# A change to a kernel

A Trainium2 kernel in raw Bass. Each change is traced through the code before it is run; then its result is given, and at the end why.

## The inputs

From the reference program:

~~~python
kernel_name = 'mk_gnn_preln_d2_gnn_r16_4a58ac'
~~~

The reference program's inputs, by name, type and shape:

~~~text
x: float32 [5000, 64]
src: int32 [165000]
dst: int32 [165000]
edge_attr_64: float32 [165000, 64]
edge_weight: float32 [165000]
L0_gnn_encW: float32 [64, 64]
L0_gnn_encb: float32 [64]
L0_gnn_eencW: float32 [64, 64]
L0_gnn_eencb: float32 [64]
L0_gnn_convW1: float32 [4, 64, 128]
L0_gnn_convb1: float32 [4, 128]
L0_gnn_convLnG: float32 [4, 128]
L0_gnn_convLnB: float32 [4, 128]
L0_gnn_convW2: float32 [4, 128, 64]
L0_gnn_convb2: float32 [4, 64]
L0_gnn_t: float32 [4]
L0_gnn_normG: float32 [4, 64]
L0_gnn_normB: float32 [4, 64]
L0_gnn_linW: float32 [64, 64]
L0_gnn_linb: float32 [64]
~~~

## The kernel

This version passes the check below. Parts that the changes do not touch are left out, as marked.

~~~python
from contextlib import ExitStack
import concourse.bass as bass
from concourse import mybir
F32 = mybir.dt.float32
BF16 = mybir.dt.bfloat16
I32 = mybir.dt.int32
ALU = mybir.AluOpType
ACT = mybir.ActivationFunctionType
AX_X = mybir.AxisListType.X
P = 128
N, D, E, L = 5000, 64, 165000, 4
D2 = 2 * D
NT = N // 125
NPAD = P * NT
K = 12
W = P * K
NW = 54
HALF = NW * W
EPAD = 2 * HALF
GT = 4
NG = K // GT
GC = GT * P
B_REAL = E - HALF - (NW - 1) * W
B_PARTS = B_REAL // K
# ... lines 25 to 36 left out
ACCS = 8
# ... lines 38 to 40 left out
class Chain:
    def __init__(self, eng, sem, base=0):
        self.eng, self.sem, self.base, self.n = eng, sem, base, 0
    def __call__(self, ins):
        self.n += 1
        ins.then_inc(self.sem, 1)
        self.eng.wait_ge(self.sem, self.base + self.n)
def gnn(nc, x, src, dst, edge_attr, edge_weight, encW, encb, eencW, eencb, W1, b1, lnG, lnB, W2, b2,
        t, normG, normB, linW, linb, out):
    def dram(name, shape, dt=F32):
        return nc.dram_tensor(name, shape, dt).ap()
    src_flat = dram("src_flat", [EPAD])
    wgt_flat = dram("wgt_flat", [EPAD])
    dst_tab = dram("dst_tab", [TILES + 1, CTILE])
    run_pen = dram("run_pen", [EPAD + 16], BF16)
    cnt_tab = dram("cnt_tab", [NPAD])
# ... lines 57 to 62 stand in the diff
        def sb(name, shape, dt=F32, ctx=whole):
            return ctx.enter_context(nc.sbuf_tensor(name, shape, dt))[tuple([slice(None)] * len(shape))]
        def sem(name):
            return whole.enter_context(nc.semaphore(name))
        ident = sb("ident", [P, P])
        ones = sb("ones", [P, P])
        attrW = sb("attrW", [P, P])
# ... lines 70 to 76 left out
        h_cur = sb("h_cur", [P, NT, D])
# ... lines 78 to 90 left out
        ps = [whole.enter_context(nc.psum_tensor(f"ps{i}", [P, 512], F32))[:, :] for i in range(8)]
        with ExitStack() as c:
# ... lines 93 to 110 left out
            before = sb("before", [P, NT], F32, c)
# ... lines 112 to 127 left out
            cleared, pool_made, id_made = sem("cleared"), sem("pool_made"), sem("id_made")
            in_dst, in_src, in_wgt, in_par, in_x, in_enc, in_bfirst = (
                sem(f"in_{n}") for n in ("dst", "src", "wgt", "par", "x", "enc", "bfirst"))
            in_prev, tdiag_ok, in_cnt, in_cpen = (sem(n) for n in ("in_prev", "tdiag_ok", "in_cnt", "in_cpen"))
            assert TILES == 3 * 512
            out_tabs, out_dst, out_pen, out_cnt = (
                sem(f"out_{n}") for n in ("tabs", "dst", "pen", "cnt"))
            dst_f, src_f, pen_f, tlast_ps, bcnt_ok, bcnt_ps, tiles_ok, cnt_ok = (
                sem(f"has_{n}") for n in ("dstf", "srcf", "penf", "tlastps", "bcnt", "bcntps", "tiles", "cnt"))
            tlast_sb, xnT_ps, xnT_sb, enc_ps, enc_sb = (
                sem(f"has_{n}") for n in ("tlastsb", "xnTps", "xnTsb", "encps", "encsb"))
            g_cleared, norm_v, norm_a, norm_g = (sem(n) for n in ("g_cleared", "norm_v", "norm_a", "norm_g"))
            RG = 2
            in_rows = [sem(f"in_rows{i}") for i in range(RG)]
            set_step = sem("set_step")
            node_ok, signs_ok = sem("node_ok"), sem("signs_ok")
            N_CLEAR = 6
            SIGNED = range(17, NT)
            with nc.Block() as block:
                @block.sync
                def _(sp):
                    real = (P - 1) * FLAT
                    for n, (dest, flat, done, pads, count) in enumerate((
# ... lines 151 to 155 left out
                        if n == 0:
                            sp.wait_ge(g_cleared, 1)
                            sp.dma_start(h_cur[0:N // NT, :, :].rearrange("p t d -> p (t d)"),
                                         x.rearrange("(p t) d -> p (t d)", t=NT)).then_inc(in_x, 16)
# ... lines 160 to 175 left out
                    sp.dma_start(cpen_b[:, :], run_pen[HALF:HALF + 1].unsqueeze(0)).then_inc(in_cpen, 16)
                    for k in range(NC_CHUNK):
                        sp.wait_ge(enc_sb, k + 1)
                        sp.dma_start(h_tab.rearrange("(p t) d -> p t d", t=NT)[:, k * CT:(k + 1) * CT, :],
                                     h_cur[:, k * CT:(k + 1) * CT, :]).then_inc(out_tabs, 16)
                    sp.wait_ge(cnt_ok, 1)
                    sp.dma_start(cnt_tab.rearrange("(p t) -> p t", t=NT), cnt_r[:, :]).then_inc(out_cnt, 16)
                    sp.wait_ge(out_cnt, 16)
# ... lines 184 to 186 left out
                    sp.wait_ge(out_tabs, 16 * (1 + 2 + ACCS + NC_CHUNK))
                @block.gpsimd
                def _(g):
                    g.iota(node_i[:, :], [[1, NT]], 0, NT).then_inc(pool_made, 1)
                    g.iota(win_i[:, :], [[W, NW]], HALF, 0).then_inc(pool_made, 1)
                    g.dma_start(b_first_i[:, :], dst[HALF:HALF + 1].partition_broadcast(P)).then_inc(in_bfirst, 16)
                    g.memset(h_cur[:, :, :], 0.0).then_inc(g_cleared, 1)
# ... lines 194 to 221 left out
                def _(a):
                    a.wait_ge(cleared, N_CLEAR)
                    a.dma_start(attrW[0:D, 0:D], eencW).then_inc(in_par, 16)
                    a.dma_start(attrW[D:D2, D:D2], eencW).then_inc(in_par, 16)
# ... lines 226 to 235 left out
                    for dest, v in ((nGs, normG), (nBs, normB)):
                        a.dma_start(dest[:, 0:L - 1, :].rearrange("p l d -> p (l d)"),
                                    v[1:L, :].rearrange("l d -> (l d)").partition_broadcast(P)).then_inc(in_par, 16)
                        a.dma_start(dest[:, L - 1, :], v[0, :].partition_broadcast(P)).then_inc(in_par, 16)
# ... lines 240 to 254 left out
                    for k in range(NC_CHUNK):
                        for half in range(2):
# ... lines 257 to 259 left out
                            a.activation(xnT[:, half, :], ps[4 + half][0:D, :], ACT.Relu).then_inc(xnT_sb, 1)
                    a.wait_ge(in_par, 16 * 17)
                @block.tensor
                def _(pe):
# ... lines 264 to 288 left out
                    pe.matmul(ps[0][:, 0:1], ones[:, :], b_cnt[:, :], start=True, stop=True).then_inc(bcnt_ps, 1)
                @block.vector
                def _(v):
# ... lines 292 to 304 left out
                    v.tensor_tensor(tdiag[:, :, :], ends.broadcast_to([P, CPART, P]),
                                    ident.unsqueeze(1).broadcast_to([P, CPART, P]), ALU.mult).then_inc(tdiag_ok, 1)
                    for i in range(3):
                        v.wait_ge(tlast_ps, i + 1)
                        v.tensor_copy(tlast_b[:, i * 512:(i + 1) * 512], ps[1 + i][:, :]).then_inc(tlast_sb, 1)
# ... lines 310 to 314 left out
                    for n in range(SIGNED[0]):
                        link(v.tensor_scalar(junk[:, :], tlast_b[:, :], node[:, n:n + 1], None, ALU.is_le, ALU.add,
                                             accum_out=cnt_t[:, n:n + 1]))
                        if n == 0:
                            v.wait_ge(in_x, 16)
# ... lines 320 to 357 left out
                    v.wait_ge(in_cpen, 16)
# ... lines 359 to 377 left out
                    link(v.tensor_scalar(cnt_t[:, :], cnt_t[:, :], float(ZROW), None, ALU.add))
                    link(v.tensor_copy(last_idx[:, :], cnt_t[:, :]))
        with ExitStack() as c:
# ... lines 381 to 386 stand in the diff
            u = [sb(f"u{i}", [P, W], F32, c) for i in range(2)]
            lg = [sb(f"lg{i}", [P, W], F32, c) for i in range(2)]
            runmax = sb("runmax", [P, W], F32, c)
            segmax = sb("segmax", [P, W], F32, c)
            ex = sb("ex", [P, W + 1], F32, c)
            uex = sb("uex", [P, W], F32, c)
            den = [sb(f"den{i}", [P, W], F32, c) for i in range(2)]
            num = [sb(f"num{i}", [P, W], F32, c) for i in range(2)]
            st_all = sb("st_all", [P, 2, 2, K, D2], F32, c)
# ... lines 396 to 423 left out
            xg_in = [[sem(f"xg_in{i}_{gr}") for gr in range(NG)] for i in range(2)]
            ea_in, idx_in, rp_in, st_out = (
                [sem(f"{n}{i}") for i in range(2)] for n in ("ea_in", "idx_in", "rp_in", "st_out"))
            z_ps, u_ok, l_ok, diff_ok, ex_ok, max_ok, sums_ok, back_ps, back_sb = (
                sem(n) for n in ("z_ps", "u_ok", "l_ok", "diff_ok", "ex_ok", "max_ok", "sums_ok", "back_ps", "back_sb"))
            dve_step, node_step, centre_step, den_ok, tcur_ok, gather_go = (
                sem(n) for n in ("dve_step", "node_step", "centre_step", "den_ok", "tcur_ok", "gather_go"))
            carry_ok, prow_ps, pold_in, pdiff_ok, pexp_ok, pnew_ok, patched = (
                sem(n) for n in ("carry_ok", "prow_ps", "pold_in", "pdiff_ok", "pexp_ok", "pnew_ok", "patched"))
            dn_in = [sem(f"dn_in{i}") for i in range(MC)]
            hin_ok, hinT_ps, hinT_sb, y_ps, ysum_ok, yroot_ok, y_ok, yT_ps, zT_sb, o_ps = (
                sem(n) for n in ("hin_ok", "hinT_ps", "hinT_sb", "y_ps", "ysum_ok", "yroot_ok", "y_ok", "yT_ps", "zT_sb",
                                 "o_ps"))
# ... lines 437 to 442 stand in the diff
            with nc.Block() as block:
# ... lines 444 to 457 stand in the diff
                        for h in range(2):
                            sp.dma_start(rp[b][h * D:(h + 1) * D, :], run_pen[bass.ds(h * HALF + w * W, W + 1)]
                                         .partition_broadcast(D)).then_inc(rp_in[b], 16)
                    sums_v = sums[0:EPAD, :].rearrange("(h w p k) c -> h w p (k c)", h=2, w=NW, p=P)
                    def store(g, w, b):
                        sp.wait_ge(back_sb, BU * (g + 1) + BS0)
# ... lines 464 to 494 stand in the diff
                        sp.dma_start(sums[bass.ds(last, 1), :], pnew.rearrange("p a d -> p (a d)")).then_inc(patched, 16)
# ... lines 496 to 506 stand in the diff
                    def window(g, i, l, b):
                        g_.wait_ge(idx_in[b], 32 * (l * PAIRS + i + 1))
                        g_.sem_inc(gather_go, 1)
                        for k in range(K):
                            if k % GT == 0:
                                g_.wait_ge(z_ps, NG * g + k // GT + 1 - NG * 2 + Z0)
                                g_.sem_inc(gather_go, 1)
                            for h in range(2):
                                g_.indirect_dma_start(xg[b][:, k, h, :], None, h_tab[:, :], bass.IndirectOffsetOnAxis(
                                    ap=idx[b][:, h, k:k + 1], axis=0)).then_inc(xg_in[b][k // GT], 16)
                    g_.sem_inc(ha_ok, 1)
                    with g_.Fori(0, L) as l:
                        g_.wait_ge(tab_out, 16 * MC * l + 16)
                        g_.sem_inc(gather_go, 1)
# ... lines 521 to 523 left out
                        g_.wait_ge(patched, 16 * (l + 1))
                        g_.sem_inc(gather_go, 1)
                        for t_ in range(NT):
                            g_.indirect_dma_start(dn[:, t_, :], None, sums[:, :], bass.IndirectOffsetOnAxis(
                                ap=last_idx[:, t_:t_ + 1], axis=0)).then_inc(dn_in[t_ // MT], 16)
                        for k in range(MC):
                            cs = slice(k * MT, (k + 1) * MT)
                            g_.wait_ge(hn_ok, MC * l + k + 1)
                            g_.sem_inc(gather_go, 1)
                            g_.tensor_tensor(h_cur[:, cs, :], h_cur[:, cs, :],
                                             ncur[:, 0:1, :].broadcast_to([P, MT, D]), ALU.mult
                                             ).then_inc(gain_ok, 1)
                            g_.wait_ge(gain_ok, MC * l + k + 1)
                            g_.sem_inc(gather_go, 1)
                            g_.tensor_tensor(h_cur[:, cs, :], h_cur[:, cs, :],
                                             ncur[:, 1:2, :].broadcast_to([P, MT, D]), ALU.add
                                             ).then_inc(ha_ok, 1)
                @block.tensor
# ... lines 542 to 549 stand in the diff
                                for h in range(2):
                                    ins = pe.matmul(ps[6 + (NG * b + gr) % 2][h * D:(h + 1) * D, j * P:(j + 1) * P],
                                                    ea[b][:, h, gr * GT + j, :], ident[:, :], start=True, stop=True)
                            ins.then_inc(at_ps, 1)
# ... lines 554 to 560 stand in the diff
                                                xg[b][:, gr * GT + j, :, :].rearrange("p h d -> p (h d)"), ident[:, :],
                                                start=False, stop=True, skip_group_check=True)
                            ins.then_inc(z_ps, 1)
                    def back(g, b):
                        for r in range(BU):
                            gr, s_ = r % NG, r // NG
                            if r == 0:
                                pe.wait_ge(den_ok, g + 1)
                            if r == NG:
                                pe.wait_ge(sums_ok, g + 1 + S0)
                            pe.wait_ge(back_sb, BU * g + r + 1 - 3 + BS0)
                            sum_v = (den, num)[s_][b].rearrange("c (p k) -> c k p", k=K)
                            for j in range(GT):
# ... lines 574 to 588 stand in the diff
                        pe.wait_ge(back_sb, BU * (g0 + NW) + BS0)
                        for j in range(4):
                            ins = pe.matmul(ps[3][0:1, j * P:(j + 1) * P], carry[:, j:j + 1], ident[:, :],
                                            start=True, stop=True)
                        ins.then_inc(prow_ps, 1)
                        pe.wait_ge(u_ok, NG * (g0 + NW) + U0)
                        base = MC * l
                        for k in range(MC + 1):
                            if k < MC:
                                pe.wait_ge(hin_ok, base + k + 1)
                                for j in range(MT):
                                    dest = ps[0][0:D, j * P:(j + 1) * P]
                                    pe.matmul(dest, h_cur[:, k * MT + j, :], ident[:, :], start=True, stop=False)
                                    ins = pe.matmul(dest, hin[:, j, :], ident[:, :], start=False, stop=True)
                                ins.then_inc(hinT_ps, 1)
                            if k:
                                pe.wait_ge(y_ok, base + k)
                                for j in range(MT):
                                    ins = pe.transpose(ps[3][:, j * P:(j + 1) * P], y[:, j, :], ident[:, :])
                                ins.then_inc(yT_ps, 1)
                            if k < MC:
                                pe.wait_ge(hinT_sb, base + k + 1)
                                for j in range(MT):
                                    ins = pe.matmul(ps[6 + k % 2][:, j * P:(j + 1) * P],
                                                    hinT[:, j * P:(j + 1) * P], W1c[:, :], start=True, stop=True)
                                ins.then_inc(y_ps, 1)
                            if k:
                                pe.wait_ge(zT_sb, base + k)
                                if k > 1:
                                    pe.wait_ge(x_ok, base + k - 1)
                                for j in range(MT):
# ... lines 620 to 625 stand in the diff
                    a.sem_inc(at_sb, A0)
                    a.sem_inc(l_ok, L0)
# ... lines 628 to 638 stand in the diff
                        for gr in range(NG):
                            a.wait_ge(z_ps, NG * g + gr + 1 + Z0)
                            a.activation(u[b].rearrange("c (p k) -> c k p", k=K)[:, gr * GT:(gr + 1) * GT, :],
                                         ps[gr].rearrange("c (k p) -> c k p", p=P), ACT.Relu, bias=attrB[:, 0:1]
                                         ).then_inc(u_ok, 1)
                        a.wait_ge(u_ok, NG * (g + 1) + U0)
                        a.activation(lg[b][:, :], u[b][:, :], ACT.Identity, bias=tcur[:, 1:2], scale=tcur[:, 0:1]
                                     ).then_inc(l_ok, 1)
                    def empty(g, i, l, b):
                        a.wait_ge(st_out[b], 32 * (l * PAIRS + i) + 32)
                        for r in range(BU):
                            gr, s_ = r % NG, r // NG
                            a.wait_ge(back_ps, BU * g + r + 1 + BP0)
                            a.activation(st[b].rearrange("p h k c -> p k h c")[:, gr * GT:(gr + 1) * GT, :,
                                                                               s_ * D:(s_ + 1) * D],
                                         ps[3 + r % 3].rearrange("p (k h c) -> p k h c", k=GT, h=2), ACT.Copy
                                         ).then_inc(back_sb, 1)
# ... lines 656 to 674 stand in the diff
                        a.wait_ge(pdiff_ok, l + 1)
                        a.activation(pdiff[:, :, :], pdiff[:, :, :], ACT.Exp, scale=-1.0).then_inc(pexp_ok, 1)
                        base = MC * l
                        for k in range(MC + 3):
                            if k < MC:
                                a.wait_ge(hinT_ps, base + k + 1)
                                a.activation(hinT[0:D, :], ps[0][0:D, :], ACT.Copy).then_inc(hinT_sb, 1)
                            if 0 < k <= MC:
# ... lines 683 to 685 left out
                                a.activation(zT[:, :], ps[3][:, :], ACT.Relu, scale=lncur[:, 0:1], bias=lncur[:, 1:2]
# ... lines 687 to 703 left out
                                a.activation(xroot[:, k % 2, :], xroot[:, k % 2, :], ACT.Sqrt, scale=1.0 / D, bias=ln_eps[:, 0:1]
                                             ).then_inc(xroot_ok, 1)
                            if k > 2:
# ... lines 707 to 712 stand in the diff
                    v.sem_inc(sums_ok, S0)
                    STEPS = 6
                    def window(g, w, i, l, b):
                        link = Chain(v, dve_step, g * STEPS)
                        v.wait_ge(l_ok, g + 1 + L0)
                        link(v.tensor_tensor_scan(runmax[:, :], rp[b][:, 0:W], lg[b][:, :], carry[:, 0:1],
                                                  ALU.min, ALU.max))
                        v.tensor_tensor_scan(segmax[:, ::-1], rp[b][:, 1:W + 1][:, ::-1], runmax[:, ::-1], -BIG,
# ... lines 721 to 723 left out
                        v.tensor_copy(wmax[:, bass.ds(w, 1)], segmax[:, 0:1])
                        v.tensor_tensor(ex[:, 1:W + 1], segmax[:, :], lg[b][:, :], ALU.subtract).then_inc(diff_ok, 1)
# ... lines 726 to 750 left out
                    with v.Fori(0, L) as l:
# ... lines 752 to 764 left out
                        v.tensor_scalar(tcur[:, 1:2], tcur[:, 0:1], EPS, None, ALU.mult).then_inc(tcur_ok, 1)
# ... lines 766 to 813 left out
        with ExitStack() as c:
            TW = 2 * K
            TB = 8
# ... lines 817 to 827 left out
            flat = sb("flat", [P, K, 2], F32, c)
# ... lines 829 to 832 left out
            tri = sb("tri", [P, P], F32, c)
            djunk = sb("djunk", [P, P], F32, c)
            trash_i = sb("trash_i", [P, 1], I32, c)
            trash = sb("trash", [P, 1], F32, c)
            hT = sb("hT", [D, 2, MT * P], F32, c)
            squares = sb("squares", [P, MT, D], BF16, c)
            froot = sb("froot", [P, 2, MT], F32, c)
            fmean = sb("fmean", [P, MT], F32, c)
# ... lines 841 to 856 stand in the diff
            ROUNDS = TW // ACCS
            PAIRS = NW // 2
            with nc.Block() as block:
                @block.sync
                def _(sp):
                    split = sp.value_load(patch_i[0:1, 1:2], min_val=0, max_val=N - 1)
                    heads = run_head[0:EPAD, :].rearrange("(h w p k) d -> h w p (k d)", h=2, w=NW, p=P)
                    def load_heads(w, b):
                        sp.wait_ge(hdT_ps, NG * w - NG + HP0)
                        for h in range(2):
                            sp.dma_start(hd[b][:, h, :, :].rearrange("p k d -> p (k d)"), heads[h, w]).then_inc(hd_in[b], 16)
                    def load_lists(w, b):
                        sp.wait_ge(scan_ok, w + 1)
                        for h in range(2):
                            sp.dma_start(rp[b][h * D:(h + 1) * D, :], run_pen[bass.ds(h * HALF + w * W, W)]
                                         .partition_broadcast(D)).then_inc(run_in[b], 16)
                        sp.wait_ge(tgt_ok, w + 1)
                        sp.sem_inc(load_go, 1)
                        for h in range(2):
                            piece = bass.ds(h * HALF + w * W, W)
                            for dest, lst in ((sf, src_flat), (wl, wgt_flat)):
                                sp.dma_start(dest[b][:, h, :], lst[piece].rearrange("(p k) -> p k", k=K)).then_inc(ls_in[b], 16)
                            sp.dma_start(srcB[b][:, h, :], src_flat[bass.ds(h * HALF + w * W, W)]
# ... lines 880 to 895 stand in the diff
                    with sp.Fori(1, PAIRS) as i:
                        for b in range(2):
                            load_heads(2 * i + b, b)
# ... lines 899 to 905 left out
                    sp.wait_ge(tab_sum, ACCS)
                    sp.dma_start(out.rearrange("(p t) d -> p (t d)", t=NT),
                                 xin[0:N // NT, :, :].rearrange("p t d -> p (t d)")).then_inc(out_ok, 16)
                    sp.wait_ge(out_ok, 16)
                @block.gpsimd
                def _(g_):
                    g_.sem_inc(landed, 1)
                    g_.iota(trash_i[:, :], [[1, 1]], TRASH, 1).then_inc(ftrash, 1)
                    g_.wait_ge(fclr, 2)
                    g_.affine_select(out=tri[:, :], in_=tri[:, :], compare_op=ALU.is_gt, fill=0.0, base=0,
                                     pattern=[[-1, P]], channel_multiplier=1).then_inc(ftri, 1)
                    for t_ in range(NT):
                        if t_ % MT == 0:
                            g_.wait_ge(fh_ok, t_ // MT + 1)
                        g_.indirect_dma_start(run_head[:, :], bass.IndirectOffsetOnAxis(
# ... lines 921 to 934 stand in the diff
                                ap=tgt[b][:, t_:t_ + 1], axis=0), vm[b][:, t_, :], None,
                                compute_op=ALU.add).then_inc(added[i], 16)
                    scatter(0, 0, first=True)
                    with g_.Fori(1, PAIRS) as i:
# ... lines 939 to 942 left out
                def _(pe):
                    pe.sem_inc(merged_ps, MP0)
                    pe.sem_inc(hdT_ps, HP0)
                    pe.sem_inc(gh_ps, GP0)
                    for k in range(MC):
                        s_ = k % 2
                        if k > 1:
                            pe.wait_ge(fT_sb, k - 1)
                        for j in range(MT):
                            ins = pe.transpose(ps[s_][0:D, j * P:(j + 1) * P], h_cur[:, k * MT + j, :], ident[:, :])
                        ins.then_inc(fT_ps, 1)
                        pe.wait_ge(fT_sb, k + 1)
                        if k > 1:
                            pe.wait_ge(fo_ok, k - 1)
# ... lines 957 to 959 left out
                        ins.then_inc(fo_ps, 1)
                    pe.wait_ge(fo_ok, MC)
                    def forward(w, i, b):
                        pe.wait_ge(hd_in[b], 32 * (i + 1))
                        for gr in range(NG):
                            pe.wait_ge(hdT_sb, NG * w + gr + 1 - NG + HS0)
                            for j in range(GT):
                                for h in range(2):
                                    ins = pe.matmul(ps[HBANK[gr]][h * D:(h + 1) * D, j * P:(j + 1) * P],
                                                    hd[b][:, h, gr * GT + j, :], ident[:, :], start=True, stop=True)
                            ins.then_inc(hdT_ps, 1)
                    def merge(w, b):
                        pe.wait_ge(scan_ok, w + 1 + SC0)
                        for gr in range(NG):
                            pe.wait_ge(gh_sb, NG * w + gr + 1 - NG + GS0)
# ... lines 975 to 979 left out
                        for q in range(NB):
                            slot = (NB * b + q) % 2
                            pe.wait_ge(gh_sb, NG * w + q + 1 + GS0)
                            pe.wait_ge(eq_ok, NB * w + q + 1)
                            pe.wait_ge(v_sb, NB * w + q + 1 - 2 + V0)
                            for j in range(TB):
                                t_ = q * TB + j
                                ins = pe.matmul(ps[MBANK[slot]][:, j * D:(j + 1) * D], eqw[:, q, j, :],
                                                gh[b][:, t_ // 2, t_ % 2, :], start=True, stop=True)
                            ins.then_inc(merged_ps, 1)
# ... lines 990 to 999 left out
                def _(a):
                    a.sem_inc(v_sb, V0)
                    a.sem_inc(hdT_sb, HS0)
                    a.sem_inc(gh_sb, GS0)
                    for k in range(MC + 1):
                        if k < MC:
                            a.wait_ge(fT_ps, k + 1)
                            if k > 1:
                                a.wait_ge(fo_ps, k - 1)
                            a.activation(hT[:, k % 2, :], ps[k % 2][0:D, :], ACT.Copy).then_inc(fT_sb, 1)
# ... lines 1010 to 1018 left out
                    def heads(w, i, b):
# ... lines 1020 to 1022 left out
                        for gr in range(NG):
                            a.wait_ge(hdT_ps, NG * w + gr + 1 + HP0)
                            a.activation(hdT[b].rearrange("c (p k) -> c k p", k=K)[:, gr * GT:(gr + 1) * GT, :],
                                         ps[HBANK[gr]].rearrange("c (k p) -> c k p", p=P), ACT.Copy).then_inc(hdT_sb, 1)
                    def rows(w, b):
                        a.wait_ge(merged_ps, NB * (w - 1) + MP0)
                        for gr in range(NG):
                            a.wait_ge(gh_ps, NG * w + gr + 1 + GP0)
                            a.activation(gh[b].rearrange("p k h d -> p (k h d)")[:, gr * 512:(gr + 1) * 512],
                                         ps[GBANK[gr]][:, :], ACT.Copy).then_inc(gh_sb, 1)
                        a.wait_ge(landed, w + 1)
                        for q in range(NB):
                            a.wait_ge(merged_ps, NB * w + q + 1 + MP0)
                            a.activation(vm[b].rearrange("p t d -> p (t d)")[:, q * 512:(q + 1) * 512],
                                         ps[MBANK[(NB * b + q) % 2]][:, :], ACT.Copy).then_inc(v_sb, 1)
                    heads(0, 0, 0)
                    with a.Fori(0, PAIRS - 1) as i:
# ... lines 1040 to 1043 left out
                    heads(NW - 1, PAIRS - 1, 1)
                    rows(NW - 2, 0)
                    rows(NW - 1, 1)
                @block.vector
                def _(v):
                    v.sem_inc(tgt_ok, T0)
# ... lines 1050 to 1060 stand in the diff
                    for k in range(MC + 1):
                        if k:
                            v.wait_ge(fc_ok, k)
                        if k < MC:
                            cs = slice(k * MT, (k + 1) * MT)
                            v.wait_ge(fo_ps, k + 1)
                            v.tensor_tensor(xin[:, cs, :], xin[:, cs, :],
                                            ps[2 + k % 2][:, 0:MT * D].rearrange("p (t d) -> p t d", d=D), ALU.add
                                            ).then_inc(fo_ok, 1)
                            v.wait_ge(fo_ok, k + 1)
                            link(v.tensor_reduce(fmean[:, :], xin[:, cs, :], AX_X, ALU.add))
                            link(v.tensor_scalar(fmean[:, :], fmean[:, :], 1.0 / D, None, ALU.mult))
                            v.tensor_tensor(h_cur[:, cs, :], xin[:, cs, :], fmean.unsqueeze(2).broadcast_to([P, MT, D]),
                                            ALU.subtract).then_inc(fc_ok, 1)
                        if k:
# ... lines 1076 to 1080 left out
                            v.tensor_scalar(h_cur[:, cs, :], h_cur[:, cs, :], 0.0, None, ALU.max).then_inc(fh_ok, 1)
                    v.wait_ge(ftri, 1)
                    MS = TW + 4
                    def spread(w, b):
                        v.wait_ge(hdT_sb, NG * (w + 1) + HS0)
                        v.wait_ge(gh_ps, NG * (w - 1) + GP0)
# ... lines 1087 to 1089 left out
                    def targets(w, i, b):
                        link = Chain(v, m_step, w * MS)
                        v.wait_ge(ls_in[b], 96 * (i + 1))
                        for t_ in range(TW):
                            k, h = t_ // 2, t_ % 2
                            q = t_ // TB
                            if t_ % TB == 0:
                                v.wait_ge(merged_ps, NB * (w - 1) + q + 1 + MP0)
                            row = srcB[b][:, h, :].rearrange("p (e k) -> p k e", k=K)[:, k, :]
                            ins = v.tensor_scalar(eqw[:, q, t_ % TB, :], row, sf[b][:, h, k:k + 1],
                                                  wl[b][:, h, k:k + 1], ALU.is_equal, ALU.mult)
                            if t_ % TB == TB - 1:
                                ins.then_inc(eq_ok, 1)
                            link(v.scalar_tensor_tensor(out=djunk[:, :], in0=row, scalar=sf[b][:, h, k:k + 1], in1=tri[:, :],
                                                        op0=ALU.is_equal, op1=ALU.mult, accum_out=dup[:, t_:t_ + 1]))
                        v.wait_ge(landed, w + 1)
                        srcs = flat.rearrange("p k h -> p (k h)")
                        v.tensor_copy(flat[:, :, :], sf[b].rearrange("p h k -> p k h"))
                        link(v.tensor_scalar(dup[:, :], dup[:, :], 1.0, None, ALU.min))
                        link(v.tensor_scalar(move[:, :], srcs, -1.0, trash[:, 0:1], ALU.mult, ALU.add))
                        link(v.tensor_tensor(move[:, :], move[:, :], dup[:, :], ALU.mult))
# ... lines 1111 to 1117 stand in the diff
                    with v.Fori(1, PAIRS) as i:
                        spread(2 * i, 0)
                        targets(2 * i, i, 0)
                        spread(2 * i + 1, 1)
                        targets(2 * i + 1, i, 1)
                    for i in range(ACCS):
                        v.wait_ge(tab_in[i % 2], 16 * (i // 2 + 1))
                        v.tensor_tensor(xin[:, :, :], xin[:, :, :], tabs[i % 2][:, :, :], ALU.add).then_inc(tab_sum, 1)
# ... lines 1126 to 1148 left out
~~~

## The check

Each version is built for the chip and then run in the instruction-level simulator with its race detector on. The run must end, and the outputs must be finite and agree with the reference within bounds. A version can fail by a data race, a semaphore race, a deadlock, NaN or inf, wrong values, a read of memory that it has not written, or a refusal by the build. The simulator fills memory that was never written with NaN and refuses most reads of bytes that still belong to an earlier tile.

## Change 1, to the kernel above

~~~diff
--- before.py
+++ after.py
@@ -57,6 +57,7 @@
     h_tab = dram("h_tab", [NPAD, D])
     sums = dram("sums", [EPAD + P, D2])
     run_head = dram("run_head", [EPAD + NPAD, D])
+    enc_tab = dram("enc_tab", [NW, P, W])
     acc = [dram(f"acc{i}", [NPAD + P, D]) for i in range(ACCS)]
     ZROW = EPAD
     with ExitStack() as whole:
@@ -381,6 +382,7 @@
             xg = [sb(f"xg{i}", [P, K, 2, D], F32, c) for i in range(2)]
             ea = [sb(f"ea{i}", [P, 2, K, D], F32, c) for i in range(2)]
             at = sb("at", [P, NG, GC], F32, c)
+            enc = [sb(f"enc{i}", [P, NG, GC], F32, c) for i in range(2)]
             idx = [sb(f"idx{i}", [P, 2, K], I32, c) for i in range(2)]
             rp = [sb(f"rp{i}", [P, W + 1], BF16, c) for i in range(2)]
             keep = [sb(f"keep{i}", [P, W], BF16, c) for i in range(2)]
@@ -437,6 +439,8 @@
             x_ok, xsum_ok, xroot_ok, hn_ok, ha_ok, gain_ok, h_ok, tab_out = (
                 sem(n) for n in ("x_ok", "xsum_ok", "xroot_ok", "hn_ok", "ha_ok", "gain_ok", "h_ok", "tab_out"))
             at_ps, at_sb, heads_zero, load_go = sem("at_ps"), sem("at_sb"), sem("heads_zero"), sem("load_go")
+            code_ps, code_sb = sem("code_ps"), sem("code_sb")
+            code_in, code_out = ([sem(f"{n}{i}") for i in range(2)] for n in ("code_in", "code_out"))
             BU = 2 * NG
             Z0, U0, L0, M0, S0, BP0, BS0, A0 = 2 * NG, NG, 2, 2, 2, 2 * BU, 3, 2
             PAIRS = NW // 2
@@ -444,14 +448,19 @@
                 @block.sync
                 def _(sp):
                     last = sp.value_load(patch_i[0:1, 0:1], min_val=HALF, max_val=EPAD - 1)
-                    def load(g, w, b, parts=P):
+                    def load(g, w, b, parts=P, first=False):
                         sp.wait_ge(z_ps, NG * g + NG - NG * 2 + Z0)
                         for h in range(2):
                             n = parts if h else P
                             piece = bass.ds(h * HALF + w * W, n * K)
                             sp.dma_start(idx[b][0:n, h, :], src[piece].rearrange("(p k) -> p k", k=K)).then_inc(idx_in[b], 16)
-                            sp.dma_start(ea[b][0:n, h, :, :], edge_attr[piece, :].rearrange("(p k) f -> p k f", k=K)
-                                         ).then_inc(ea_in[b], 16)
+                            if first:
+                                sp.dma_start(ea[b][0:n, h, :, :], edge_attr[piece, :].rearrange("(p k) f -> p k f", k=K)
+                                             ).then_inc(ea_in[b], 16)
+                        if not first:
+                            sp.dma_start(enc[b].rearrange("c g e -> c (g e)"),
+                                         enc_tab[bass.ds(w, 1), :, :].rearrange("o c e -> (o c) e")
+                                         ).then_inc(code_in[b], 16)
                         sp.wait_ge(max_ok, g + 1)
                         sp.wait_ge(l_ok, g + 1)
                         sp.sem_inc(load_go, 1)
@@ -464,31 +473,41 @@
                         for h in range(2):
                             sp.dma_start(sums_v[h, w], st[b][:, h, :, :].rearrange("p k c -> p (k c)")
                                          ).then_inc(st_out[b], 16)
+                    def store_codes(g, w, b):
+                        sp.wait_ge(code_sb, NG * (g + 1))
+                        sp.dma_start(enc_tab[bass.ds(w, 1), :, :].rearrange("o c e -> (o c) e"),
+                                     enc[b].rearrange("c g e -> c (g e)")).then_inc(code_out[b], 16)
                     head_pieces = run_head[0:EPAD, :].rearrange("(g p i) d -> g p (i d)", g=L * NW, p=P)
                     def clear(g):
                         sp.dma_start(head_pieces[g], zeros[:, :]).then_inc(heads_zero, 16)
                     def store_nodes(k):
                         sp.dma_start(h_tab.rearrange("(p t) d -> p t d", t=NT)[:, k * MT:(k + 1) * MT, :],
                                      h_cur[:, k * MT:(k + 1) * MT, :]).then_inc(tab_out, 16)
-                    sp.sem_inc(tab_out, 16)
-                    load(0, 0, 0)
-                    load(1, 1, 1)
-                    with sp.Fori(0, L) as l:
+                    def layer(l, first):
                         with sp.Fori(0, PAIRS - 2) as i:
                             for b in range(2):
-                                load(l * NW + 2 * i + 2 + b, 2 * i + 2 + b, b)
+                                load(l * NW + 2 * i + 2 + b, 2 * i + 2 + b, b, P, first)
+                                if first:
+                                    store_codes(2 * i + b, 2 * i + b, b)
                                 store(l * NW + 2 * i + b, 2 * i + b, b)
                                 clear(l * NW + 2 * i + b)
                         for b in range(2):
-                            load(l * NW + NW - 2 + b, NW - 2 + b, b, B_PARTS if b else P)
+                            load(l * NW + NW - 2 + b, NW - 2 + b, b, B_PARTS if b else P, first)
+                            if first:
+                                store_codes(NW - 4 + b, NW - 4 + b, b)
                             store(l * NW + NW - 4 + b, NW - 4 + b, b)
                             clear(l * NW + NW - 4 + b)
                         for b in range(2):
+                            if first:
+                                store_codes(NW - 2 + b, NW - 2 + b, b)
                             store(l * NW + NW - 2 + b, NW - 2 + b, b)
                             clear(l * NW + NW - 2 + b)
                         for b in range(2):
                             sp.wait_ge(st_out[b], 32 * PAIRS * (l + 1) + 32)
                         sp.dma_start(pold.rearrange("p a d -> p (a d)"), sums[bass.ds(last, 1), :]).then_inc(pold_in, 16)
+                        if first:
+                            for b in range(2):
+                                sp.wait_ge(code_out[b], 16 * PAIRS + 16)
                         for b in range(2):
                             load((l + 1) * NW + b, b, b)
                         sp.wait_ge(pnew_ok, l + 1)
@@ -496,11 +515,18 @@
                         for k in range(MC):
                             sp.wait_ge(h_ok, MC * l + k + 1)
                             store_nodes(k)
+                    sp.sem_inc(tab_out, 16)
+                    load(0, 0, 0, P, True)
+                    load(1, 1, 1, P, True)
+                    layer(0, True)
+                    with sp.Fori(1, L) as l:
+                        layer(l, False)
                     sp.wait_ge(tab_out, 16 * MC * L + 16)
                     sp.wait_ge(heads_zero, 16 * L * NW)
                     for b in range(2):
                         sp.wait_ge(idx_in[b], 32 * (PAIRS * L + 1))
-                        sp.wait_ge(ea_in[b], 32 * (PAIRS * L + 1))
+                        sp.wait_ge(ea_in[b], 32 * PAIRS)
+                        sp.wait_ge(code_in[b], 16 * (PAIRS * (L - 1) + 1))
                         sp.wait_ge(rp_in[b], 32 * (PAIRS * L + 1))
                 @block.gpsimd
                 def _(g_):
@@ -542,8 +568,8 @@
                 def _(pe):
                     pe.sem_inc(z_ps, Z0)
                     pe.sem_inc(back_ps, BP0)
-                    def forward(g, i, l, b):
-                        pe.wait_ge(ea_in[b], 32 * (l * PAIRS + i + 1))
+                    def encode(g, i, b):
+                        pe.wait_ge(ea_in[b], 32 * (i + 1))
                         for gr in range(NG):
                             pe.wait_ge(at_sb, NG * g + gr + 1 - 2 + A0)
                             for j in range(GT):
@@ -554,7 +580,21 @@
                         for gr in range(NG):
                             pe.wait_ge(u_ok, NG * g + gr + 1 - NG + U0)
                             pe.wait_ge(at_sb, NG * g + gr + 1 + A0)
-                            pe.matmul(ps[gr][:, :], attrW[:, :], at[:, gr, :], start=True, stop=True)
+                            pe.matmul(ps[gr][:, :], attrW[:, :], at[:, gr, :], start=True, stop=True
+                                      ).then_inc(code_ps, 1)
+                    def recall(g, i, l, b):
+                        pe.wait_ge(code_in[b], 16 * ((l - 1) * PAIRS + i + 1))
+                        for gr in range(NG):
+                            pe.wait_ge(u_ok, NG * g + gr + 1 - NG + U0)
+                            pe.matmul(ps[gr][:, :], ident[:, :], enc[b][:, gr, :], start=True, stop=True)
+                    def forward(g, i, l, b, first):
+                        if first:
+                            encode(g, i, b)
+                        else:
+                            recall(g, i, l, b)
+                        for gr in range(NG):
+                            if first:
+                                pe.wait_ge(code_sb, NG * g + gr + 1)
                             pe.wait_ge(xg_in[b][gr], 32 * GT * (l * PAIRS + i + 1))
                             for j in range(GT):
                                 ins = pe.matmul(ps[gr][:, j * P:(j + 1) * P],
@@ -574,15 +614,15 @@
                                 ins = pe.transpose(ps[3 + r % 3][:, j * P:(j + 1) * P], sum_v[:, gr * GT + j, :],
                                                    ident[:, :])
                             ins.then_inc(back_ps, 1)
-                    with pe.Fori(0, L) as l:
+                    def layer(l, first):
                         g0 = l * NW
-                        forward(g0, 0, l, 0)
+                        forward(g0, 0, l, 0, first)
                         with pe.Fori(0, PAIRS - 1) as i:
-                            forward(g0 + 2 * i + 1, i, l, 1)
+                            forward(g0 + 2 * i + 1, i, l, 1, first)
                             back(g0 + 2 * i, 0)
-                            forward(g0 + 2 * i + 2, i + 1, l, 0)
+                            forward(g0 + 2 * i + 2, i + 1, l, 0, first)
                             back(g0 + 2 * i + 1, 1)
-                        forward(g0 + NW - 1, PAIRS - 1, l, 1)
+                        forward(g0 + NW - 1, PAIRS - 1, l, 1, first)
                         back(g0 + NW - 2, 0)
                         back(g0 + NW - 1, 1)
                         pe.wait_ge(carry_ok, l + 1)
@@ -620,6 +660,9 @@
                                     ins = pe.matmul(ps[2][:, j * D:(j + 1) * D], zT[:, j * P:(j + 1) * P], W2c[:, :],
                                                     start=True, stop=True)
                                 ins.then_inc(o_ps, 1)
+                    layer(0, True)
+                    with pe.Fori(1, L) as l:
+                        layer(l, False)
                 @block.scalar
                 def _(a):
                     a.sem_inc(u_ok, U0)
@@ -628,11 +671,19 @@
                     a.sem_inc(back_sb, BS0)
                     for b in range(2):
                         a.sem_inc(st_out[b], 32)
-                    def logits(g, i, l, b):
+                        a.sem_inc(code_out[b], 16)
+                    def codes(g, i, b):
                         for gr in range(NG):
                             a.wait_ge(z_ps, NG * (g - 1) + gr + 1 + Z0)
                             a.wait_ge(at_ps, NG * g + gr + 1)
                             a.activation(at[:, gr, :], ps[6 + (NG * b + gr) % 2][:, :], ACT.Copy).then_inc(at_sb, 1)
+                        a.wait_ge(code_out[b], 16 * i + 16)
+                        for gr in range(NG):
+                            a.wait_ge(code_ps, NG * g + gr + 1)
+                            a.activation(enc[b][:, gr, :], ps[gr][:, :], ACT.Copy).then_inc(code_sb, 1)
+                    def logits(g, i, l, b, first):
+                        if first:
+                            codes(g, i, b)
                         a.wait_ge(sums_ok, g + 1 - 2 + S0)
                         a.wait_ge(rp_in[b], 32 * (l * PAIRS + i + 1))
                         a.activation(keep[b][:, :], rp[b][:, 0:W], ACT.Relu, scale=1.0 / BIG)
@@ -656,19 +707,19 @@
                     def exponentials(g):
                         a.wait_ge(diff_ok, g + 1)
                         a.activation(ex[:, :], ex[:, :], ACT.Exp, scale=-1.0).then_inc(ex_ok, 1)
-                    with a.Fori(0, L) as l:
+                    def layer(l, first):
                         g0 = l * NW
                         a.wait_ge(tcur_ok, l + 1)
-                        logits(g0, 0, l, 0)
+                        logits(g0, 0, l, 0, first)
                         exponentials(g0)
                         with a.Fori(0, PAIRS - 1) as i:
-                            logits(g0 + 2 * i + 1, i, l, 1)
+                            logits(g0 + 2 * i + 1, i, l, 1, first)
                             empty(g0 + 2 * i, i, l, 0)
                             exponentials(g0 + 2 * i + 1)
-                            logits(g0 + 2 * i + 2, i + 1, l, 0)
+                            logits(g0 + 2 * i + 2, i + 1, l, 0, first)
                             empty(g0 + 2 * i + 1, i, l, 1)
                             exponentials(g0 + 2 * i + 2)
-                        logits(g0 + NW - 1, PAIRS - 1, l, 1)
+                        logits(g0 + NW - 1, PAIRS - 1, l, 1, first)
                         empty(g0 + NW - 2, PAIRS - 1, l, 0)
                         exponentials(g0 + NW - 1)
                         empty(g0 + NW - 1, PAIRS - 1, l, 1)
@@ -707,6 +758,9 @@
                                 cs = slice((k - 3) * MT, (k - 2) * MT)
                                 a.wait_ge(ha_ok, base + k - 2 + 1)
                                 a.activation(h_cur[:, cs, :], h_cur[:, cs, :], ACT.Relu).then_inc(h_ok, 1)
+                    layer(0, True)
+                    with a.Fori(1, L) as l:
+                        layer(l, False)
                 @block.vector
                 def _(v):
                     v.sem_inc(max_ok, M0)
@@ -841,16 +895,15 @@
             finv = sb("finv", [P, MT], F32, c)
             xin = sb("xin", [P, NT, D], F32, c)
             tabs = [x_acc, h_cur]
-            fx_in, fclr, ftri, ftrash, fT_ps, fT_sb, fo_ps, fo_ok, f_step, fh_ok, h2_out, hb_in = (
-                sem(f"f_{n}") for n in ("xin", "clr", "tri", "trash", "Tps", "Tsb", "ops", "ook", "step", "hok", "h2out",
-                                        "hbin"))
+            fclr, ftri, ftrash, fT_ps, fT_sb, fo_ps, fo_ok, fh_ok = (
+                sem(f"f_{n}") for n in ("clr", "tri", "trash", "Tps", "Tsb", "ops", "ook", "hok"))
             lin_ok, fc_ok, fsum_ok, froot_ok = (sem(f"f_{n}") for n in ("lin", "centred", "sum", "root"))
             hd_in, ls_in, run_in = ([sem(f"{n}{i}") for i in range(2)] for n in ("hd_in", "ls_in", "run_in"))
             added = [sem(f"added{i}") for i in range(ACCS)]
             heads_out, hdT_ps, hdT_sb, scan_ok, gh_ps, gh_sb = (
                 sem(n) for n in ("heads_out", "hdT_ps", "hdT_sb", "scan_ok", "gh_ps", "gh_sb"))
-            eq_ok, merged_ps, v_sb, tgt_ok, m_step, scat_go, landed = (
-                sem(n) for n in ("eq_ok", "merged_ps", "v_sb", "tgt_ok", "m_step", "scat_go", "landed"))
+            eq_ok, merged_ps, v_sb, tgt_ok, m_step, landed = (
+                sem(n) for n in ("eq_ok", "merged_ps", "v_sb", "tgt_ok", "m_step", "landed"))
             tab_in, tab_sum, out_ok = [sem("tab_in0"), sem("tab_in1")], sem("tab_sum"), sem("out_ok")
             MP0, V0, T0, HP0, HS0, SC0, GP0, GS0 = 2 * NB, 2, 2, 2 * NG, NG, 2, 2 * NG, NG
             HBANK, GBANK, MBANK = (0, 1, 2), (3, 6, 7), (4, 5)
@@ -880,16 +933,16 @@
                                          .partition_broadcast(P)).then_inc(ls_in[b], 16)
                     sp.wait_ge(fclr, 1)
                     sp.dma_start(xin[0:N // NT, :, :].rearrange("p t d -> p (t d)"),
-                                 x.rearrange("(p t) d -> p (t d)", t=NT)).then_inc(fx_in, 16)
+                                 x.rearrange("(p t) d -> p (t d)", t=NT)).then_inc(in_x, 16)
                     for b in range(2):
                         load_lists(b, b)
                     sp.wait_ge(fh_ok, MC)
                     sp.dma_start(h_tab.rearrange("(p t) d -> p (t d)", t=NT),
-                                 h_cur.rearrange("p t d -> p (t d)")).then_inc(h2_out, 16)
-                    sp.wait_ge(h2_out, 16)
+                                 h_cur.rearrange("p t d -> p (t d)")).then_inc(out_cnt, 16)
+                    sp.wait_ge(out_cnt, 32)
                     with nc.allow_non_contiguous_dma("one row, as a column"):
                         sp.dma_start(hs[1][D:D2, W - 1:W], h_tab[bass.ds(split, 1), :].rearrange("a d -> d a")
-                                     ).then_inc(hb_in, 16)
+                                     ).then_inc(in_cpen, 16)
                     sp.wait_ge(heads_out, 16 * NT)
                     load_heads(0, 0)
                     load_heads(1, 1)
@@ -921,14 +974,14 @@
                             ap=first_idx[:, t_:t_ + 1], axis=0), h_cur[:, t_, :], None).then_inc(heads_out, 16)
                     def scatter(w, b, first=False):
                         g_.wait_ge(v_sb, NB * (w + 1) + V0)
-                        g_.sem_inc(scat_go, 1)
+                        g_.sem_inc(gather_go, 1)
                         g_.wait_ge(tgt_ok, w + 1 + T0)
-                        g_.sem_inc(scat_go, 1)
+                        g_.sem_inc(gather_go, 1)
                         for t_ in range(TW):
                             i, r = t_ % ACCS, t_ // ACCS
                             if not first or r:
                                 g_.wait_ge(added[i], 16 * (ROUNDS * w + r))
-                                g_.sem_inc(landed if t_ == ACCS - 1 else scat_go, 1)
+                                g_.sem_inc(landed if t_ == ACCS - 1 else gather_go, 1)
                             elif t_ == ACCS - 1:
                                 g_.sem_inc(landed, 1)
                             g_.indirect_dma_start(acc[i][:, :], bass.IndirectOffsetOnAxis(
@@ -1050,11 +1103,11 @@
                     v.sem_inc(scan_ok, SC0)
                     v.memset(xin[:, :, :], 0.0).then_inc(fclr, 1)
                     v.memset(tri[:, :], 1.0).then_inc(fclr, 1)
-                    link = Chain(v, f_step)
+                    link = Chain(v, centre_step, 9)
                     link(v.memset(hs[1][0:D, W - 1:W], 0.0))
                     v.wait_ge(ftrash, 1)
                     link(v.tensor_copy(trash[:, :], trash_i[:, :]))
-                    v.wait_ge(fx_in, 16)
+                    v.wait_ge(in_x, 32)
                     v.tensor_tensor(xin[:, :, :], xin[:, :, :], linbs.unsqueeze(1).broadcast_to([P, NT, D]), ALU.add
                                     ).then_inc(lin_ok, 1)
                     v.wait_ge(lin_ok, 1)
@@ -1111,7 +1164,7 @@
                         link(v.tensor_tensor(move[:, :], move[:, :], srcs, ALU.add))
                         v.tensor_copy(tgt[b][:, :], move[:, :]).then_inc(tgt_ok, 1)
                     targets(0, 0, 0)
-                    v.wait_ge(hb_in, 16)
+                    v.wait_ge(in_cpen, 32)
                     spread(0, 0)
                     spread(1, 1)
                     targets(1, 0, 1)
~~~

### Trace

1. The hunks in order.
 - DRAM `enc_tab` [NW, P, W] is added.
 - SBUF `enc[0..1]` is added: [P, 3, 512] F32, 6144 bytes each, 12288 per partition.
 - Semaphores `code_ps`, `code_sb`, `code_in[2]`, `code_out[2]` are added.
 - Sync: `load` gains `first`, `store_codes` is added, and the layer body is peeled into `layer(0, True)` plus `Fori(1, L)`. The final counts change.
 - Tensor: `forward` splits into `encode` (layer 0) and `recall` (layers 1 to 3). Both write `ps[0..2]`.
 - Scalar: `codes` copies `ps[gr]` to `enc[b]` in layer 0. Layers 1 to 3 drop the `at` copies.
 - Last stage: `fx_in`, `f_step`, `h2_out`, `hb_in`, `scat_go` give way to `in_x`, `centre_step` (base 9), `out_cnt`, `in_cpen`, `gather_go`.

2. Space and semaphore totals. The `sb` list is partly left out, so the 12288 bytes cannot be added to a total. Six semaphores come and five go. The sum over all creations is not formed here.

3. Layer 0, `enc[b]` as a buffer. Does ACT overwrite codes still being stored? `codes` waits `code_out[b] >= 16 * i + 16`.
 - At i=0 the seed 16 meets it.
 - At i=1 it needs 32, which is the store of window b.
 - At i=26 it needs 432, the seed plus 26 stores.
 - Each store waits `code_sb >= NG * (g + 1)`: 3 for g=0, 162 for g=53.
 
 Only one store per `b` is in flight, because the next one needs codes that waited for the previous one. The full 16 per DMA is always awaited. This closes.

4. Can layer 0 deadlock? `codes(g)` needs `store_codes(g-2)`.
 - Sync issues that after `load(g)`, which waits `z_ps` >= 3g+3, i.e. window g-2 finished.
 - Before `load(g)` stands `store(g-3)`, which needs `empty(g-3)` on ACT. For g=4, ACT runs `logits(2)`, `empty(1)`, `exponentials(2)`, `logits(3)`, `empty(2)`, `exponentials(3)`, then `logits(4)`, so `empty(1)` is earlier.
 - PE runs `back(g-2)` before `forward(g)`.
 
 At the tail, `store_codes(50)` and `store_codes(51)` follow the loads of 52 and 53, and `store_codes(52)` and `store_codes(53)` precede their `store` calls. There is no cycle.

5. PSUM in layer 0. PE writes `attrW` products to `ps[gr]` and increments `code_ps`. ACT reads the bank and increments `code_sb`. PE waits `code_sb >= NG * g + gr + 1` before the accumulating gather matmuls. ACT may read `ps[gr+1]` while PE writes `ps[gr]`, which are different banks. The Trainium skill's PSUM page allows a synchronised read in the middle of a group, and the written bits stay set. This closes.

6. DRAM `enc_tab`. Its first read is `load(NW + b, b, b)` at the end of layer 0. Before it stands `sp.wait_ge(code_out[b], 16 * PAIRS + 16)` = 448 for both b, i.e. the seed plus 27 stores. All 54 pieces are written over all P rows. For the short window 53, the upper rows of half 1 hold codes of stale window-51 attributes, the same rows that `ea` held before. This closes.

7. Counts. `code_in[b]` receives one load at the end of layer 0. Each of layers 1 to 3 then adds 27, giving 82. The final wait is 16 * (27*3+1) = 16*82. `recall` at l=1, i=0 waits 16; at l=3, i=26 it waits 16*81. `ea_in` ends at 32*27. `idx_in` is unchanged at 32*109. These agree.

8. `enc[b]` reloaded in later layers. `load(g)` waits for `z_ps` of window g-2, raised by matmuls behind the `recall` matmuls that read `enc[b]`. Matmuls complete in program order, so this closes.

9. Which waits went with the `at` block? The former `forward` waited `at_sb >= NG * g + gr + 1 + A0` before writing `ps[gr]`. That increment came from an ACT copy of the new window. At a layer's first window ACT reaches that copy only after its node phase, including `a.wait_ge(ha_ok, base + k - 2 + 1)`. `recall` keeps only `code_in` and `u_ok`. What now orders the first `recall` of layer l against the node phase of layer l-1, which uses `ps[0]`, `ps[2]`, `ps[3]`, `ps[6]`, `ps[7]`?
 - `recall` writes banks 0, 1 and 2.
 - Bank 0: its last reader is the ACT copy to `hinT`. PE itself waits `hinT_sb, base + k + 1` for k = MC-1, so bank 0 is ordered.
 - Bank 1: the printed node phase on PE does not use it.
 - Bank 2: PE writes `ps[2][:, j * D:(j + 1) * D]` and increments `o_ps`. Reuse is guarded by `pe.wait_ge(x_ok, base + k - 1)`, so the consumer that raises `x_ok` must have read the bank.

10. Bank 2 by hand. A 512-wide bank over P=128 gives MT=4 and MC=10. In layer 0, k=10 is the last trip.
 - PE waits `zT_sb >= 10` and `x_ok >= 9`, writes chunk 9 to `ps[2]` and increments `o_ps`. The body ends there; nothing in it waits `x_ok >= 10`.
 - The next PE code is `forward(54, 0, 1, 0, False)`.
 - `recall` waits `code_in[0] >= 16`. That load is issued by sync before `sp.wait_ge(pnew_ok, l + 1)`, with no dependence on the node chunks.
 - It waits `u_ok >= 3*54 + gr + 1`. For gr=2 that is 165, which is U0=3 plus 162 from layer 0. PE already waited for it at `pe.wait_ge(u_ok, NG * (g0 + NW) + U0)`.
 - It then writes `ps[2][:, :]` with `start=True`.

11. Could some other wait close it? The `xg_in` wait, which follows the new `h_tab` and so the whole node phase, stands after the `recall` matmuls. `pe.Fori` is opened inside the PE block, and every cross-engine order printed comes from semaphores. The reader of chunk 9 stands in left-out lines, but it must follow `o_ps` = 10 and raises `x_ok`, which PE does not await. So PE overwrites bank 2 with nothing ordered against that read. The same happens entering layers 2 and 3. The Trainium skill's PSUM page also makes such an overlap a bank collision.

12. Last stage.
 - `in_x` goes 16 to 32, `out_cnt` 16 to 32 and `in_cpen` 16 to 32, each matching its new wait.
 - `gather_go` has no printed waiter.
 - `centre_step` with base 9 depends on left-out increments. If the base were wrong it would matter only after the main stage.

13. Weighing. The layer-0 handshake, the DRAM table and the counts hold. The removed `at_sb` waits were the only printed order between the last read of `ps[2]` in a layer and the next layer's first write to it. That fault exists on every schedule and is met on entering layer 1, ahead of any doubt about `centre_step`. The forecast is a data race on PSUM bank 2.

Verdict before the run: it fails with a data race (chance of passing: 7 in 100).

### Result

The version failed with a data race.

~~~text
PsumBankConflict: PSUM bank conflict (core 0): DVE READ(ps2) and the earlier PE WRITE(ps2) both use PSUM bank 2, partitions 0-31, and nothing orders them: the earlier instruction is PE instruction #3693 and engine DVE is only synchronized with PE instructions through #3690.
Prior Instruction I-2393 :  PE Matmult wait:S[u_ok]>=R[PE_tmp_2390] out=[dt.float32@ps2_set:[[512, 128], [1, 512]]] in=[dt.float32@enc0_set+1024:[[1536, 128], [1, 512]], dt.float32@ident_set:[[128, 128], [1, 128]]] start_tensor_calc=True stop_tensor_calc=True tile_size=(128, 128) tile_position=(0, 0) 
Current Instruction I-4504 : DVE TensorTensor wait:S[o_ps]>=R[DVE_tmp_4487] out=[dt.float32@x_acc_set+2304:[[2560, 128], [1, 256]]] in=[dt.float32@x_acc_set+2304:[[2560, 128], [1, 256]], dt.float32@ps2_set:[[512, 128], [1, 256]]] op=AluOpType.add  update:S[x_ok]++1
~~~

## Trying a fix

Step 10 found it: `enc0_set+1024` is the `gr=2` `recall` matmul into `ps2`, released by `u_ok` alone; the DVE add raising `x_ok` is the unawaited chunk-9 read. PE must await `x_ok` at `base + MC` after its node loop, covering layers 1 to 3.

~~~diff
--- before.py
+++ after.py
@@ -661,4 +661,5 @@
                                                     start=True, stop=True)
                                 ins.then_inc(o_ps, 1)
+                        pe.wait_ge(x_ok, base + MC)
                     layer(0, True)
                     with pe.Fori(1, L) as l:
~~~

DVE raises `x_ok` once per chunk, so `base + MC` means that the last read of `ps[2]` is over before `recall` can write the bank. That add needs `o_ps`, already raised, and no later PE work is apparent in its path, so a deadlock is unlikely. No space or semaphore is added. The main doubt left is the base 9 of `centre_step`, whose increments stand in left-out lines. Chance of passing: 85 in 100.

The patched version passed the check.

The patched version passed, which confirms the wait at `base + MC`. It cures the fault and orders a little more than the fault needs: `recall` on banks 0 and 1 waits too, and the last layer's wait guards no `recall`. "released by `u_ok` alone" omits `code_in`, which `recall` awaits first. That `x_ok` rises once per chunk was inferred partly from left-out lines. The `centre_step` hunk was not tested alone; the patched version was not run on a chip.

## Why change 1 failed

The rule is the checker's: two engines that use one PSUM bank and quadrant need an order between them. The PSUM page of the Trainium skill supports it: such accesses at once collide. A chip could read overwritten sums or raise `PSUM_COLLISION`; this version was not run on one.

In the passing kernel the `at_sb` wait protected bank 2, since ACT reached those copies only after the `ha_ok` waits of its node phase. That `ha_ok`, raised behind `hn_ok`, follows the bank-2 read rests partly on left-out lines.

The trace in hindsight. The forecast of a data race on bank 2 was right. Steps 9 and 10 decided it and hold. The message confirms MT=4 and chunk 9: 256 columns, at offset 2304 = 36 * 64. Step 11 inferred the bank-2 reader from left-out lines; the message names it as the DVE add into `x_acc` that raises `x_ok`. Steps 2 and 12 left space, the semaphore total and the `centre_step` base 9 open. The patched version keeps all of these and passed the check as a whole, so none of them made it fail in the simulator.

To carry over. When a change drops a stage whose handshake made one engine wait for another, list every bank that the code behind it uses, and find which remaining order covers another engine's last use of the same bank and quadrant, across a loop boundary too.
